# A change to a kernel

A Trainium2 kernel in Tile for eight cores. Each change is traced through the code before it is run; then its result is given, and at the end why.

## The kernel

This version passes the check below.

~~~python
import numpy as np
import ml_dtypes
import concourse.bass as bass
import concourse.tile as tile
from concourse import mybir
from concourse.kernels.custom_comms.mesh import tile_mesh_allgather_device
F32 = mybir.dt.float32
BF16 = mybir.dt.bfloat16
ACTF = mybir.ActivationFunctionType
OP = mybir.AluOpType
AX = mybir.AxisListType
GROUPS = [list(range(8))]
EPS = 1e-5
CAP = 640.0
def input_shard_spec():
    return {}
def _tables():
    bf = ml_dtypes.bfloat16
    slopes = 0.5 ** np.arange(16, dtype=np.float64)
    idx = np.arange(128)
    eye = np.eye(128)
    upper = (idx[:, None] < idx[None, :]).astype(np.float64)
    center = eye - 1.0 / 128.0
    sq = np.concatenate([eye, upper, np.ones((128, 128)), center], axis=1).astype(bf)
    dec = np.exp(-slopes[None, :, None] * np.abs(idx[:, None, None] - idx[None, None, :]))
    dec = dec.reshape(128, 2048).astype(bf)
    fq = np.stack([np.exp(-slopes[None, :] * (128 - idx[:, None])), np.exp(-slopes[None, :] * idx[:, None])], axis=2)
    mask = (((idx[:, None] % 32) // 8) == np.arange(4)[None, :]) / np.sqrt(8.0)
    stat = np.concatenate([fq.reshape(128, 32), mask], axis=1).astype(np.float32)
    per = np.zeros((8, 128, 224 + 16), np.float32)
    for c in range(8):
        f = np.zeros((128, 7, 16, 2))
        for t in range(1, 8):
            if c + t < 8:
                f[:, t - 1, :, 0] = np.exp(-slopes[None, :] * (128 * (t - 1) + idx[:, None]))
            else:
                f[:, t - 1, :, 1] = np.exp(-slopes[None, :] * (128 * (8 - t) - idx[:, None]))
        per[c, :, :224] = f.reshape(128, 224)
        before = (np.arange(8) < c).astype(np.float32)
        per[c, :, 224:232] = before
        per[c, :, 232:240] = 1.0
    return sq, dec, stat, per
def kernel(tc, ins, outs):
    nc = tc.nc
    out = outs[0]
    ins = {k: v[:] for k, v in ins.items()}
    x = ins["L0_attn_x"]
    sq_np, dec_np, stat_np, per_np = _tables()
    sq_d = nc.inline_tensor(sq_np, name="tab_sq")
    dec_d = nc.inline_tensor(dec_np, name="tab_dec")
    stat_d = nc.inline_tensor(stat_np, name="tab_stat")
    per_d = nc.inline_tensor(per_np, name="tab_per")
    pid = nc.sync.partition_id()
    with (
        nc.allow_non_contiguous_dma("small vectors"),
        nc.allow_low_precision("bf16 matmul operands"),
        tc.sbuf_pool(name="const", bufs=1) as cp,
        tc.sbuf_pool(name="work", bufs=2) as wp,
        tc.sbuf_pool(name="probs", bufs=3) as pp,
        tc.psum_pool(name="ps_s", bufs=2) as ps_s,
        tc.psum_pool(name="ps_a", bufs=1) as ps_a,
        tc.psum_pool(name="ps_m", bufs=3) as ps_m,
    ):
        def ct(shape, dt, name):
            return cp.tile(shape, dt, name=name)
        def mt(shape, dt, name):
            return ps_m.tile(shape, dt, name=name, tag="m")
        qw_n = ct([128, 3, 128], BF16, "qw_n")
        nc.scalar.dma_start(out=qw_n[:], in_=ins["L0_attn_qkv_w"].rearrange("(a p) d -> p a d", p=128))
        sq = ct([128, 512], BF16, "sq")
        nc.scalar.dma_start(out=sq[:], in_=sq_d[:])
        ident, upper, ones, center = (sq[:, i * 128:(i + 1) * 128] for i in range(4))
        xn = []
        for t in range(8):
            xt_ = ct([128, 2, 128], BF16, f"xn{t}")
            off = ((pid + t) % 8) * 128
            nc.sync.dma_start(out=xt_[:], in_=x[:, bass.ds(off, 128), :].rearrange("b p d -> p b d"))
            xn.append(xt_)
        stat = ct([128, 36], F32, "stat")
        nc.gpsimd.dma_start(out=stat[:], in_=stat_d[:])
        rows = ct([8, 128], BF16, "rows")
        nc.gpsimd.memset(rows[:], 0.0)
        qb = ins["L0_attn_qkv_b"].rearrange("(h e d) -> e h d", e=3, d=8)
        nc.gpsimd.dma_start(out=rows[0:1, :].rearrange("p (h d) -> p h d", d=8), in_=qb[0:1])
        nc.gpsimd.dma_start(out=rows[1:2, :].rearrange("p (h d) -> p h d", d=8), in_=qb[2:3])
        for r, nm in enumerate(["L0_ffn_ln1_weight", "L0_ffn_ln1_bias", "L0_ffn_ln2_weight", "L0_ffn_ln2_bias"]):
            nc.gpsimd.dma_start(out=rows[2 + r:3 + r, :], in_=ins[nm].unsqueeze(0))
        orow = ct([1, 128], BF16, "orow")
        nc.gpsimd.dma_start(out=orow[:], in_=ins["L0_attn_out_b"].unsqueeze(0))
        per = ct([128, 240], F32, "per")
        nc.sync.dma_start(out=per[:], in_=per_d[bass.ds(pid, 1)].rearrange("o p f -> (o p) f"))
        dec = ct([128, 2, 1024], BF16, "dec")
        nc.scalar.dma_start(out=dec[:].rearrange("p a f -> p (a f)"), in_=dec_d[:])
        ow_n = ct([128, 128], BF16, "ow_n")
        nc.sync.dma_start(out=ow_n[:], in_=ins["L0_attn_out_w"])
        w2_n = ct([128, 2, 128], BF16, "w2_n")
        nc.sync.dma_start(out=w2_n[:], in_=ins["L0_ffn_qkv_weight"].rearrange("(a p) d -> p a d", p=128))
        pw_n = ct([128, 128], BF16, "pw_n")
        nc.sync.dma_start(out=pw_n[:], in_=ins["L0_ffn_proj_weight"])
        rw_b = ct([128, 8], BF16, "rw_b")
        nc.sync.dma_start(out=rw_b[:], in_=ins["L0_ffn_router_weight"])
        m1 = ct([128, 8, 512], BF16, "m1")
        nc.sync.dma_start(out=m1[:], in_=ins["L0_ffn_moe_w1"].rearrange("e d f -> d e f"))
        m2 = ct([128, 8, 4, 128], BF16, "m2")
        nc.sync.dma_start(out=m2[:], in_=ins["L0_ffn_moe_w2"].rearrange("e (c p) d -> p e c d", p=128))
        fq = stat[:, 0:32].rearrange("p (h s) -> p h s", s=2)
        mask4 = stat[:, 32:36]
        ftab = per[:, 0:224].rearrange("p (t h s) -> p t h s", t=7, h=16)
        mhalf = ct([128, 1], F32, "mhalf")
        nc.gpsimd.memset(mhalf[:], -0.5)
        ps = mt([128, 3, 128], BF16, "ps_qw")
        for a in range(3):
            nc.tensor.transpose(ps[:, a, :], qw_n[:, a, :], ident)
        wT = ct([128, 3, 16, 8], BF16, "wT")
        nc.vector.tensor_copy(wT[:], ps[:].rearrange("p a c -> p (a c)").rearrange("p (h e d) -> p e h d", e=3, d=8))
        wqT, wkT, wvT = (wT[:, i].rearrange("p h d -> p (h d)") for i in range(3))
        psr = mt([128, 8], BF16, "ps_rows")
        nc.tensor.transpose(psr[:], rows[:], ident[0:8, 0:8])
        cols = ct([128, 8], F32, "cols")
        nc.vector.tensor_copy(cols[:], psr[:])
        bq, bv, l1w, l1b, l2w, l2b = (cols[:, i:i + 1] for i in range(6))
        xT = [ct([128, 2, 128], BF16, f"xT{t}") for t in range(8)]
        kT = [ct([128, 2, 128], BF16, f"kT{t}") for t in range(8)]
        qx = [ct([128, 4, 128], BF16, f"qx{b}") for b in range(2)]
        v0 = [ct([128, 16, 9], BF16, f"v0{b}") for b in range(2)]
        vv = [[ct([128, 16, 2, 9], BF16, f"vv{b}_{t}") for t in range(1, 8)] for b in range(2)]
        for b in range(2):
            nc.gpsimd.memset(v0[b][:, :, 8:9], 1.0)
            for t in range(1, 8):
                nc.gpsimd.tensor_copy(vv[b][t - 1][:, :, :, 8:9], ftab[:, t - 1].unsqueeze(3))
        def prep(t):
            p1 = mt([128, 2, 128], BF16, "ps_xt")
            for b in range(2):
                nc.tensor.transpose(p1[:, b, :], xn[t][:, b, :], ident)
            nc.vector.tensor_copy(xT[t][:], p1[:])
            p2 = mt([128, 2, 128], F32, "ps_k")
            nc.tensor.matmul(p2[:].rearrange("p b n -> p (b n)"), wkT, xT[t][:].rearrange("p b n -> p (b n)"), start=True, stop=True)
            nc.vector.tensor_copy(kT[t][:], p2[:])
            if t == 0:
                p3 = mt([128, 2, 128], F32, "ps_q")
                nc.tensor.matmul(p3[:].rearrange("p b n -> p (b n)"), wqT, xT[0][:].rearrange("p b n -> p (b n)"), start=True, stop=True)
                for b in range(2):
                    for s in range(4):
                        nc.vector.tensor_scalar(qx[b][:, s, :], p3[:, b, :], bq, mask4[:, s:s + 1], op0=OP.add, op1=OP.mult)
            p4 = mt([128, 2, 16, 8], F32, "ps_v")
            for b in range(2):
                nc.tensor.matmul(p4[:, b].rearrange("p h d -> p (h d)"), xT[t][:, b, :], wvT, start=True, stop=True)
            for b in range(2):
                if t == 0:
                    nc.vector.tensor_copy(v0[b][:, :, 0:8], p4[:, b])
                else:
                    nc.vector.tensor_tensor(
                        vv[b][t - 1][:, :, :, 0:8],
                        p4[:, b].unsqueeze(2).broadcast_to([128, 16, 2, 8]),
                        ftab[:, t - 1].unsqueeze(3).broadcast_to([128, 16, 2, 8]),
                        op=OP.mult)
        def scores(b, t):
            for g in range(2):
                sp = ps_s.tile([128, 2, 512], F32, name="sp", tag="s")
                for rr in range(2):
                    r = 2 * g + rr
                    nc.tensor.matmul(sp[:, rr, :], kT[t][32 * r:32 * r + 32, b, :],
                                     qx[b][32 * r:32 * r + 32].rearrange("p s n -> p (s n)"), start=True, stop=True)
                pr = pp.tile([128, 8, 128], BF16, name="pr", tag="pr")
                nc.scalar.activation(pr[:].rearrange("p h n -> p (h n)"), sp[:].rearrange("p r n -> p (r n)"), ACTF.Exp)
                if t == 0:
                    pd = wp.tile([128, 8, 128], BF16, name="pd", tag="pd")
                    nc.vector.tensor_mul(pd[:].rearrange("p h n -> p (h n)"), pr[:].rearrange("p h n -> p (h n)"), dec[:, g, :])
                    pr = pd
                for hh in range(8):
                    h = 8 * g + hh
                    if t == 0:
                        nc.tensor.matmul(acc[b][:, h, 18:27], pr[:, hh, :], v0[b][:, h, :], start=(h == 0), stop=(h == 15), skip_group_check=True)
                    else:
                        nc.tensor.matmul(acc[b][:, h, 0:18], pr[:, hh, :], vv[b][t - 1][:, h].rearrange("p s d -> p (s d)"), start=False, stop=(t == 7), skip_group_check=True)
        acc = {}
        def finish_attn(b):
            t1 = wp.tile([128, 16, 2, 9], F32, name="t1", tag="t1")
            nc.vector.tensor_tensor(t1[:], acc[b][:, :, 0:18].rearrange("p h (s d) -> p h s d", s=2),
                                    fq.unsqueeze(3).broadcast_to([128, 16, 2, 9]), op=OP.mult)
            t2 = wp.tile([128, 16, 9], F32, name="t2", tag="t2")
            nc.vector.tensor_add(t2[:], t1[:, :, 0, :], acc[b][:, :, 18:27])
            nc.vector.tensor_add(t2[:], t2[:], t1[:, :, 1, :])
            rc = wp.tile([128, 16, 1], F32, name="rc", tag="rc")
            nc.vector.reciprocal(rc[:], t2[:, :, 8:9])
            o = wp.tile([128, 16, 8], BF16, name="o", tag="o")
            nc.vector.tensor_tensor(o[:], t2[:, :, 0:8], rc[:].broadcast_to([128, 16, 8]), op=OP.mult)
            return o
        def transpose_sb(src, dt, idt, name, evac=None):
            p = mt([128, 128], dt, "ps_" + name)
            nc.tensor.transpose(p[:], src, idt)
            return p
        late = {}
        def late_weights():
            p = mt([128, 4, 128], BF16, "ps_lw")
            nc.tensor.transpose(p[:, 0, :], ow_n[:], ident)
            nc.tensor.transpose(p[:, 1, :], pw_n[:], ident)
            nc.tensor.transpose(p[:, 2, :], w2_n[:, 0, :], ident)
            nc.tensor.transpose(p[:, 3, :], w2_n[:, 1, :], ident)
            lw = ct([128, 4, 128], BF16, "lw")
            nc.vector.tensor_copy(lw[:], p[:])
            late["woT"], late["wpT"] = lw[:, 0, :], lw[:, 1, :]
            w2T = lw[:, 2:4, :].rearrange("p a c -> p (a c)")
            w2s = ct([128, 256], BF16, "w2s")
            nc.vector.tensor_scalar(w2s[:], w2T, l1w, None, op0=OP.mult)
            pc = mt([128, 256], F32, "ps_c")
            nc.tensor.matmul(pc[:], center, w2s[:], start=True, stop=True)
            w2c = ct([128, 256], BF16, "w2c")
            nc.vector.tensor_copy(w2c[:], pc[:])
            late["w2c"] = w2c
            bb = ct([128, 128], BF16, "bb")
            nc.vector.tensor_copy(bb[:], l1b.broadcast_to([128, 128]))
            pb = mt([128, 256], F32, "ps_b")
            nc.tensor.matmul(pb[:], bb[:], w2T, start=True, stop=True)
            b2 = ct([128, 256], F32, "b2")
            nc.vector.tensor_copy(b2[:], pb[:])
            late["b2"] = b2
            bvb = ct([128, 1], BF16, "bvb")
            nc.vector.tensor_copy(bvb[:], bv)
            pt = mt([1, 128], F32, "ps_t")
            nc.tensor.matmul(pt[:], bvb[:], lw[:, 0, :], start=True, stop=True)
            bt = ct([1, 128], BF16, "bt")
            nc.vector.tensor_tensor(bt[:], pt[:], orow[:], op=OP.add)
            late["bt"] = bt
            rwf = ct([128, 8], F32, "rwf")
            nc.vector.tensor_copy(rwf[:], rw_b[:])
            late["rw"] = rwf
            idf = ct([128, 128], F32, "idf")
            nc.vector.tensor_copy(idf[:], ident)
            late["idf"] = idf
        def stats(src, name, two=False):
            st = wp.tile([128, 6], F32, name="st", tag="st")
            nc.vector.bn_stats(st[:], src)
            mv = wp.tile([128, 2], F32, name="mv", tag="mv" + name)
            nc.vector.bn_aggr(mv[:], st[:])
            n = 2 if two else 1
            ve = wp.tile([128, n], F32, name="ve", tag="ve" + name)
            if two:
                nc.vector.tensor_scalar(ve[:, 1:2], mv[:, 1:2], 1.0 + EPS, EPS * EPS, op0=OP.mult, op1=OP.add)
            nc.vector.tensor_scalar(ve[:, 0:1], mv[:, 1:2], EPS, None, op0=OP.add)
            rs = wp.tile([128, n], F32, name="rs", tag="rs" + name)
            nc.gpsimd.tensor_tensor(rs[:], ve[:], mhalf[:].broadcast_to([128, n]), op=OP.pow)
            return mv, rs
        st_ = {0: {}, 1: {}}
        def post_attn(b, o):
            S = st_[b]
            p = transpose_sb(o[:].rearrange("p h d -> p (h d)"), BF16, ident, "oT")
            oT = wp.tile([128, 128], BF16, name="oT", tag="oT")
            nc.vector.tensor_copy(oT[:], p[:])
            xo = xT[0][:, b, :]
            py = mt([128, 128], F32, "ps_y")
            nc.tensor.matmul(py[:], oT[:], late["woT"], start=True, stop=False)
            nc.tensor.matmul(py[:], xo, ident, start=False, stop=False)
            nc.tensor.matmul(py[:], ones[0:1, :], late["bt"][:], start=False, stop=True)
            pyT = mt([128, 128], F32, "ps_yT")
            nc.tensor.matmul(pyT[:], late["woT"], oT[:], start=True, stop=False)
            nc.tensor.matmul(pyT[:], ident, xo, start=False, stop=False)
            nc.tensor.matmul(pyT[:], late["bt"][:], ones[0:1, :], start=False, stop=True)
            yT = wp.tile([128, 128], BF16, name="yT", tag="yT")
            nc.vector.tensor_copy(yT[:], pyT[:])
            mv, rs = stats(py[:], "a", two=True)
            x1 = ct([128, 128], F32, f"x1_{b}")
            nc.vector.tensor_scalar(x1[:], py[:], mv[:, 0:1], rs[:, 0:1], op0=OP.subtract, op1=OP.mult)
            pq = mt([128, 256], F32, "ps_q2")
            nc.tensor.matmul(pq[:], yT[:], late["w2c"][:], start=True, stop=True)
            q2 = ct([128, 8, 4, 8], F32, f"q2_{b}")
            nc.vector.scalar_tensor_tensor(q2[:].rearrange("p g e d -> p (g e d)"), pq[:], rs[:, 1:2], late["b2"][:], op0=OP.mult, op1=OP.add)
            S["x1"], S["q2"] = x1, q2
            o2 = wp.tile([128, 8, 2, 8], BF16, name="o2", tag="o2")
            if b == 0:
                nc.vector.tensor_copy(o2[:], q2[:, :, 3:4, :].broadcast_to([128, 8, 2, 8]))
            else:
                a = st_[0]["q2"]
                dk = wp.tile([128, 8, 1, 8], F32, name="dk", tag="dk")
                nc.vector.tensor_sub(dk[:], q2[:, :, 2:3, :], a[:, :, 2:3, :])
                pr2 = wp.tile([128, 8, 2, 8], F32, name="pr2", tag="pr2")
                nc.vector.tensor_tensor(pr2[:], q2[:, :, 0:2, :], dk[:].broadcast_to([128, 8, 2, 8]), op=OP.mult)
                d = wp.tile([128, 8, 2], F32, name="d", tag="d")
                nc.vector.tensor_reduce(d[:], pr2[:], axis=AX.X, op=OP.add)
                th = wp.tile([128, 8, 2], F32, name="th", tag="th")
                nc.scalar.activation(th[:], d[:], ACTF.Tanh, scale=float(0.5 / np.sqrt(8.0)))
                p1 = wp.tile([128, 8, 2], F32, name="p1", tag="p1")
                nc.vector.tensor_scalar(p1[:], th[:], 0.5, 0.5, op0=OP.mult, op1=OP.add)
                dv = wp.tile([128, 8, 1, 8], F32, name="dv", tag="dv")
                nc.vector.tensor_sub(dv[:], q2[:, :, 3:4, :], a[:, :, 3:4, :])
                tm = wp.tile([128, 8, 2, 8], F32, name="tm", tag="tm")
                nc.vector.tensor_tensor(tm[:], dv[:].broadcast_to([128, 8, 2, 8]), p1[:].unsqueeze(3).broadcast_to([128, 8, 2, 8]), op=OP.mult)
                nc.vector.tensor_tensor(o2[:], tm[:], a[:, :, 3:4, :].broadcast_to([128, 8, 2, 8]), op=OP.add)
            p = transpose_sb(o2[:].rearrange("p g j d -> p (g j d)"), BF16, ident, "o2T")
            o2T = wp.tile([128, 128], BF16, name="o2T", tag="o2T")
            nc.vector.tensor_copy(o2T[:], p[:])
            ph = mt([128, 128], F32, "ps_h")
            nc.tensor.matmul(ph[:], o2T[:], late["wpT"], start=True, stop=True)
            hh = ct([128, 128], F32, f"hh_{b}")
            nc.vector.tensor_add(hh[:], ph[:], x1[:])
            base = ct([128, 128], F32, f"base_{b}")
            nc.gpsimd.tensor_tensor(base[:], hh[:], x1[:], op=OP.add)
            S["base"] = base
            mv, rs = stats(hh[:], "b")
            z = wp.tile([128, 128], F32, name="z", tag="z")
            nc.vector.tensor_scalar(z[:], hh[:], mv[:, 0:1], rs[:, 0:1], op0=OP.subtract, op1=OP.mult)
            p = transpose_sb(z[:], F32, late["idf"][:], "zT")
            x2 = ct([128, 128], BF16, f"x2_{b}")
            nc.vector.tensor_scalar(x2[:], p[:], l2w, l2b, op0=OP.mult, op1=OP.add)
            x2f = wp.tile([128, 128], F32, name="x2f", tag="x2f")
            nc.vector.tensor_scalar(x2f[:], p[:], l2w, l2b, op0=OP.mult, op1=OP.add)
            S["x2"] = x2
            pl = mt([128, 8], F32, "ps_l")
            nc.tensor.matmul(pl[:], x2f[:], late["rw"][:], start=True, stop=True)
            lg = wp.tile([128, 8], F32, name="lg", tag="lg")
            nc.vector.tensor_copy(lg[:], pl[:])
            mx = wp.tile([128, 8], F32, name="mx", tag="mx")
            nc.vector.max(mx[:], lg[:])
            ng = wp.tile([128, 1], F32, name="ng", tag="ng")
            nc.vector.tensor_scalar(ng[:], mx[:, 0:1], mx[:, 1:2], -0.5, op0=OP.add, op1=OP.mult)
            tw = wp.tile([128, 8], F32, name="tw", tag="tw")
            nc.scalar.activation(tw[:], lg[:], ACTF.Tanh, bias=ng[:])
            sel = ct([128, 8], F32, f"sel_{b}")
            nc.vector.tensor_scalar(sel[:], lg[:], mx[:, 1:2], None, op0=OP.is_ge)
            selb = ct([128, 8], BF16, f"selb_{b}")
            nc.vector.tensor_copy(selb[:], sel[:])
            w = ct([128, 8], F32, f"w_{b}")
            nc.vector.tensor_scalar(w[:], tw[:], 0.5, 0.5, op0=OP.mult, op1=OP.add)
            nc.vector.tensor_mul(w[:], w[:], sel[:])
            S["w"] = w
            pc = mt([128, 2, 8], F32, "ps_cnt")
            nc.tensor.matmul(pc[:, 0, :], upper, selb[:], start=True, stop=True)
            nc.tensor.matmul(pc[:, 1, :], ones, selb[:], start=True, stop=True)
            cnt = ct([128, 8], BF16, f"cnt_{b}")
            nc.vector.tensor_copy(cnt[:], pc[:, 1, :])
            pos = ct([128, 8], F32, f"pos_{b}")
            nc.vector.tensor_copy(pos[:], pc[:, 0, :])
            every = ct([128, 8, 8], BF16, f"every_{b}")
            tile_mesh_allgather_device(tc, every[:], cnt[:], "R p f -> S p R f", replica_groups=GROUPS)
            S["pos"], S["every"] = pos, every
        def rank_sum(every, m, name):
            tmp = wp.tile([128, 8, 8], F32, name="rtmp", tag="rtmp")
            nc.vector.tensor_tensor(tmp[:], every[:].rearrange("p r e -> p e r"), m.unsqueeze(1).broadcast_to([128, 8, 8]), op=OP.mult)
            r = wp.tile([128, 8], F32, name=name, tag=name)
            nc.vector.tensor_reduce(r[:], tmp[:], axis=AX.X, op=OP.add)
            return r
        def weights(b):
            S = st_[b]
            pos = S["pos"]
            before, allr = per[:, 224:232], per[:, 232:240]
            r0 = rank_sum(S["every"], before, "r0")
            pf = wp.tile([128, 8], F32, name="pf", tag="pf")
            nc.vector.tensor_add(pf[:], pos[:], r0[:])
            if b == 1:
                r1 = rank_sum(st_[0]["every"], allr, "r1")
                nc.vector.tensor_add(pf[:], pf[:], r1[:])
            wk = ct([128, 8], F32, f"wk_{b}")
            kp = wp.tile([128, 8], F32, name="kp", tag="kp")
            nc.vector.tensor_scalar(kp[:], pf[:], CAP, None, op0=OP.is_lt)
            nc.vector.tensor_mul(wk[:], kp[:], S["w"][:])
            S["wk"] = wk
        fin = ct([128, 2, 128], BF16, "fin")
        def moe(b):
            S = st_[b]
            am = ct([128, 128], F32, f"am_{b}")
            acts = []
            for e2 in range(4):
                g = ps_s.tile([128, 2, 4, 128], F32, name="g", tag="s")
                for j in range(2):
                    for c in range(4):
                        nc.tensor.matmul(g[:, j, c, :], m1[:, 2 * e2 + j, 128 * c:128 * c + 128], S["x2"][:], start=True, stop=True)
                ac = pp.tile([128, 2, 4, 128], BF16, name="ac", tag="ac")
                nc.scalar.activation(ac[:].rearrange("p j c n -> p (j c n)"), g[:].rearrange("p j c n -> p (j c n)"), ACTF.Gelu)
                acts.append(ac)
                p = mt([128, 2, 128], F32, "ps_e")
                for j in range(2):
                    for c in range(4):
                        nc.tensor.matmul(p[:, j, :], ac[:, j, c, :], m2[:, 2 * e2 + j, c, :], start=(c == 0), stop=(c == 3))
                for j in range(2):
                    e = 2 * e2 + j
                    prev = S["base"] if e == 0 else am
                    nc.vector.scalar_tensor_tensor(am[:], p[:, j, :], S["wk"][:, e:e + 1], prev[:], op0=OP.mult, op1=OP.add)
            mv, rs = stats(am[:], "c")
            nc.vector.tensor_scalar(fin[:, b, :], am[:], mv[:, 0:1], rs[:, 0:1], op0=OP.subtract, op1=OP.mult)
        prep(0)
        acc[0] = ps_a.tile([128, 16, 27], F32, name="acc0", tag="acc")
        for t in range(8):
            if t < 7:
                prep(t + 1)
            scores(0, t)
        late_weights()
        o = finish_attn(0)
        acc[1] = ps_a.tile([128, 16, 27], F32, name="acc1", tag="acc")
        post_attn(0, o)
        for t in range(8):
            scores(1, t)
        o = finish_attn(1)
        post_attn(1, o)
        weights(0)
        moe(0)
        weights(1)
        moe(1)
        gat = ct([128, 8, 2, 128], BF16, "gat")
        tile_mesh_allgather_device(tc, gat[:].rearrange("p r s d -> p r (s d)"), fin[:].rearrange("p s d -> p (s d)"), "R p f -> S p R f", replica_groups=GROUPS)
        for b, eng in ((0, nc.sync), (1, nc.scalar)):
            eng.dma_start(out=out[b].rearrange("(r p) d -> p r d", p=128), in_=gat[:, :, b, :])
~~~

## The check

Each version is built for the chip and then run in the instruction-level simulator with its race detector on. The run must end, and the outputs must be finite and agree with the reference within bounds. A version can fail by a data race, a semaphore race, a deadlock, NaN or inf, wrong values, a read of memory that it has not written, or a refusal by the build. The simulator fills memory that was never written with NaN and refuses most reads of bytes that still belong to an earlier tile. Tile gives a tile its slot at its first write; tiles of one tag take their slots in the order in which the code first writes them, while other ready work may be reordered; a deadlock over slots is found when the kernel is built.

## Change 1, to the kernel above

~~~diff
--- before.py
+++ after.py
@@ -14,6 +14,10 @@
 CAP = 640.0
 def input_shard_spec():
     return {}
+def _slots(c):
+    pair = (c & 4) | ((c & 2) ^ 2)
+    quad = (c & 4) ^ 4
+    return [c, c ^ 1, pair, pair + 1, quad, quad + 1, quad + 2, quad + 3]
 def _tables():
     bf = ml_dtypes.bfloat16
     slopes = 0.5 ** np.arange(16, dtype=np.float64)
@@ -21,31 +25,31 @@
     eye = np.eye(128)
     upper = (idx[:, None] < idx[None, :]).astype(np.float64)
     center = eye - 1.0 / 128.0
-    sq = np.concatenate([eye, upper, np.ones((128, 128)), center], axis=1).astype(bf)
+    head = ((idx[:, None] // 8) == np.arange(16)[None, :]).astype(np.float64)
+    first = np.concatenate([eye, head], axis=1).astype(bf)
+    sq = np.concatenate([upper, np.ones((128, 128)), center], axis=1).astype(bf)
     dec = np.exp(-slopes[None, :, None] * np.abs(idx[:, None, None] - idx[None, None, :]))
     dec = dec.reshape(128, 2048).astype(bf)
     fq = np.stack([np.exp(-slopes[None, :] * (128 - idx[:, None])), np.exp(-slopes[None, :] * idx[:, None])], axis=2)
-    mask = (((idx[:, None] % 32) // 8) == np.arange(4)[None, :]) / np.sqrt(8.0)
-    stat = np.concatenate([fq.reshape(128, 32), mask], axis=1).astype(np.float32)
-    per = np.zeros((8, 128, 224 + 16), np.float32)
+    stat = fq.reshape(128, 32).astype(np.float32)
+    per = np.zeros((8, 128, 224 + 8), np.float32)
     for c in range(8):
         f = np.zeros((128, 7, 16, 2))
-        for t in range(1, 8):
-            if c + t < 8:
-                f[:, t - 1, :, 0] = np.exp(-slopes[None, :] * (128 * (t - 1) + idx[:, None]))
+        for t, j in enumerate(_slots(c)[1:]):
+            if j > c:
+                f[:, t, :, 0] = np.exp(-slopes[None, :] * (128 * (j - c - 1) + idx[:, None]))
             else:
-                f[:, t - 1, :, 1] = np.exp(-slopes[None, :] * (128 * (8 - t) - idx[:, None]))
+                f[:, t, :, 1] = np.exp(-slopes[None, :] * (128 * (c - j) - idx[:, None]))
         per[c, :, :224] = f.reshape(128, 224)
-        before = (np.arange(8) < c).astype(np.float32)
-        per[c, :, 224:232] = before
-        per[c, :, 232:240] = 1.0
-    return sq, dec, stat, per
+        per[c, :, 224:232] = (np.arange(8) < c).astype(np.float32)
+    return first, sq, dec, stat, per
 def kernel(tc, ins, outs):
     nc = tc.nc
     out = outs[0]
     ins = {k: v[:] for k, v in ins.items()}
     x = ins["L0_attn_x"]
-    sq_np, dec_np, stat_np, per_np = _tables()
+    first_np, sq_np, dec_np, stat_np, per_np = _tables()
+    first_d = nc.inline_tensor(first_np, name="tab_first")
     sq_d = nc.inline_tensor(sq_np, name="tab_sq")
     dec_d = nc.inline_tensor(dec_np, name="tab_dec")
     stat_d = nc.inline_tensor(stat_np, name="tab_stat")
@@ -56,41 +60,51 @@
         nc.allow_low_precision("bf16 matmul operands"),
         tc.sbuf_pool(name="const", bufs=1) as cp,
         tc.sbuf_pool(name="work", bufs=2) as wp,
-        tc.sbuf_pool(name="probs", bufs=3) as pp,
+        tc.sbuf_pool(name="probs", bufs=4) as pp,
         tc.psum_pool(name="ps_s", bufs=2) as ps_s,
-        tc.psum_pool(name="ps_a", bufs=1) as ps_a,
-        tc.psum_pool(name="ps_m", bufs=3) as ps_m,
+        tc.psum_pool(name="ps_a", bufs=2) as ps_a,
+        tc.psum_pool(name="ps_m", bufs=2) as ps_m,
     ):
         def ct(shape, dt, name):
             return cp.tile(shape, dt, name=name)
         def mt(shape, dt, name):
             return ps_m.tile(shape, dt, name=name, tag="m")
+        first = ct([128, 144], BF16, "first")
+        nc.scalar.dma_start(out=first[:], in_=first_d[:])
+        ident, head = first[:, 0:128], first[:, 128:144]
         qw_n = ct([128, 3, 128], BF16, "qw_n")
         nc.scalar.dma_start(out=qw_n[:], in_=ins["L0_attn_qkv_w"].rearrange("(a p) d -> p a d", p=128))
-        sq = ct([128, 512], BF16, "sq")
-        nc.scalar.dma_start(out=sq[:], in_=sq_d[:])
-        ident, upper, ones, center = (sq[:, i * 128:(i + 1) * 128] for i in range(4))
-        xn = []
-        for t in range(8):
-            xt_ = ct([128, 2, 128], BF16, f"xn{t}")
-            off = ((pid + t) % 8) * 128
-            nc.sync.dma_start(out=xt_[:], in_=x[:, bass.ds(off, 128), :].rearrange("b p d -> p b d"))
-            xn.append(xt_)
-        stat = ct([128, 36], F32, "stat")
+        qbr = ct([1, 16, 3, 8], BF16, "qbr")
+        nc.scalar.dma_start(out=qbr[:].rearrange("p h e d -> p (h e d)"), in_=ins["L0_attn_qkv_b"].unsqueeze(0))
+        qbp = ct([1, 3, 16, 8], BF16, "qbp")
+        nc.gpsimd.tensor_copy(qbp[:], qbr[:].rearrange("p h e d -> p e h d"))
+        c2 = (pid & 4) + 2 - (pid & 2)
+        c4 = 4 - (pid & 4)
+        c1 = (pid & 6) + 1 - (pid & 1)
+        xn0 = ct([128, 2, 128], BF16, "xn0")
+        nc.sync.dma_start(out=xn0[:], in_=x[:, bass.ds(pid * 128, 128), :].rearrange("b p d -> p b d"))
+        xn1 = ct([128, 2, 128], BF16, "xn1")
+        nc.sync.dma_start(out=xn1[:], in_=x[:, bass.ds(c1 * 128, 128), :].rearrange("b p d -> p b d"))
+        per = ct([128, 232], F32, "per")
+        nc.sync.dma_start(out=per[:], in_=per_d[bass.ds(pid, 1)].rearrange("o p f -> (o p) f"))
+        xn2 = [ct([128, 2, 128], BF16, f"xn2{b}") for b in range(2)]
+        xn4 = [ct([128, 4, 128], BF16, f"xn4{b}") for b in range(2)]
+        dec = ct([128, 2, 1024], BF16, "dec")
+        for b in range(2):
+            nc.sync.dma_start(out=xn2[b][:], in_=x[b, bass.ds(c2 * 128, 256), :].rearrange("(n p) d -> p n d", p=128))
+            nc.sync.dma_start(out=xn4[b][:], in_=x[b, bass.ds(c4 * 128, 512), :].rearrange("(n p) d -> p n d", p=128))
+            if b == 0:
+                nc.sync.dma_start(out=dec[:].rearrange("p a f -> p (a f)"), in_=dec_d[:])
+        stat = ct([128, 32], F32, "stat")
         nc.gpsimd.dma_start(out=stat[:], in_=stat_d[:])
-        rows = ct([8, 128], BF16, "rows")
-        nc.gpsimd.memset(rows[:], 0.0)
-        qb = ins["L0_attn_qkv_b"].rearrange("(h e d) -> e h d", e=3, d=8)
-        nc.gpsimd.dma_start(out=rows[0:1, :].rearrange("p (h d) -> p h d", d=8), in_=qb[0:1])
-        nc.gpsimd.dma_start(out=rows[1:2, :].rearrange("p (h d) -> p h d", d=8), in_=qb[2:3])
+        sq = ct([128, 384], BF16, "sq")
+        nc.gpsimd.dma_start(out=sq[:], in_=sq_d[:])
+        upper, ones, center = (sq[:, i * 128:(i + 1) * 128] for i in range(3))
+        rows = ct([4, 128], BF16, "rows")
         for r, nm in enumerate(["L0_ffn_ln1_weight", "L0_ffn_ln1_bias", "L0_ffn_ln2_weight", "L0_ffn_ln2_bias"]):
-            nc.gpsimd.dma_start(out=rows[2 + r:3 + r, :], in_=ins[nm].unsqueeze(0))
+            nc.gpsimd.dma_start(out=rows[r:r + 1, :], in_=ins[nm].unsqueeze(0))
         orow = ct([1, 128], BF16, "orow")
         nc.gpsimd.dma_start(out=orow[:], in_=ins["L0_attn_out_b"].unsqueeze(0))
-        per = ct([128, 240], F32, "per")
-        nc.sync.dma_start(out=per[:], in_=per_d[bass.ds(pid, 1)].rearrange("o p f -> (o p) f"))
-        dec = ct([128, 2, 1024], BF16, "dec")
-        nc.scalar.dma_start(out=dec[:].rearrange("p a f -> p (a f)"), in_=dec_d[:])
         ow_n = ct([128, 128], BF16, "ow_n")
         nc.sync.dma_start(out=ow_n[:], in_=ins["L0_attn_out_w"])
         w2_n = ct([128, 2, 128], BF16, "w2_n")
@@ -103,95 +117,132 @@
         nc.sync.dma_start(out=m1[:], in_=ins["L0_ffn_moe_w1"].rearrange("e d f -> d e f"))
         m2 = ct([128, 8, 4, 128], BF16, "m2")
         nc.sync.dma_start(out=m2[:], in_=ins["L0_ffn_moe_w2"].rearrange("e (c p) d -> p e c d", p=128))
-        fq = stat[:, 0:32].rearrange("p (h s) -> p h s", s=2)
-        mask4 = stat[:, 32:36]
+        fq = stat[:].rearrange("p (h s) -> p h s", s=2)
         ftab = per[:, 0:224].rearrange("p (t h s) -> p t h s", t=7, h=16)
+        before = per[:, 224:232]
         mhalf = ct([128, 1], F32, "mhalf")
         nc.gpsimd.memset(mhalf[:], -0.5)
+        one_row = ct([1, 128], BF16, "one_row")
+        nc.gpsimd.memset(one_row[:], 1.0)
         ps = mt([128, 3, 128], BF16, "ps_qw")
         for a in range(3):
             nc.tensor.transpose(ps[:, a, :], qw_n[:, a, :], ident)
         wT = ct([128, 3, 16, 8], BF16, "wT")
         nc.vector.tensor_copy(wT[:], ps[:].rearrange("p a c -> p (a c)").rearrange("p (h e d) -> p e h d", e=3, d=8))
         wqT, wkT, wvT = (wT[:, i].rearrange("p h d -> p (h d)") for i in range(3))
-        psr = mt([128, 8], BF16, "ps_rows")
-        nc.tensor.transpose(psr[:], rows[:], ident[0:8, 0:8])
-        cols = ct([128, 8], F32, "cols")
-        nc.vector.tensor_copy(cols[:], psr[:])
-        bq, bv, l1w, l1b, l2w, l2b = (cols[:, i:i + 1] for i in range(6))
-        xT = [ct([128, 2, 128], BF16, f"xT{t}") for t in range(8)]
-        kT = [ct([128, 2, 128], BF16, f"kT{t}") for t in range(8)]
-        qx = [ct([128, 4, 128], BF16, f"qx{b}") for b in range(2)]
+        hm = ct([128, 16, 128], BF16, "hm")
+        nc.vector.tensor_copy(hm[:, 0:8], head[:, 0:8].unsqueeze(2).broadcast_to([128, 8, 128]))
+        nc.gpsimd.tensor_copy(hm[:, 8:16], head[:, 8:16].unsqueeze(2).broadcast_to([128, 8, 128]))
+        xTo = [ct([128, 128], BF16, f"xTo{b}") for b in range(2)]
+        xTg = [{1: ct([128, 1, 128], BF16, f"xTa{b}"), 2: ct([128, 2, 128], BF16, f"xTb{b}"), 4: ct([128, 4, 128], BF16, f"xTc{b}")} for b in range(2)]
+        kTg = [{0: ct([128, 1, 128], BF16, f"kTo{b}"), 1: ct([128, 1, 128], BF16, f"kTa{b}"), 2: ct([128, 2, 128], BF16, f"kTb{b}"), 4: ct([128, 4, 128], BF16, f"kTc{b}")} for b in range(2)]
+        qx = [[ct([128, 8, 128], BF16, f"qx{b}{g}") for g in range(2)] for b in range(2)]
         v0 = [ct([128, 16, 9], BF16, f"v0{b}") for b in range(2)]
         vv = [[ct([128, 16, 2, 9], BF16, f"vv{b}_{t}") for t in range(1, 8)] for b in range(2)]
         for b in range(2):
             nc.gpsimd.memset(v0[b][:, :, 8:9], 1.0)
             for t in range(1, 8):
                 nc.gpsimd.tensor_copy(vv[b][t - 1][:, :, :, 8:9], ftab[:, t - 1].unsqueeze(3))
-        def prep(t):
-            p1 = mt([128, 2, 128], BF16, "ps_xt")
-            for b in range(2):
-                nc.tensor.transpose(p1[:, b, :], xn[t][:, b, :], ident)
-            nc.vector.tensor_copy(xT[t][:], p1[:])
-            p2 = mt([128, 2, 128], F32, "ps_k")
-            nc.tensor.matmul(p2[:].rearrange("p b n -> p (b n)"), wkT, xT[t][:].rearrange("p b n -> p (b n)"), start=True, stop=True)
-            nc.vector.tensor_copy(kT[t][:], p2[:])
-            if t == 0:
-                p3 = mt([128, 2, 128], F32, "ps_q")
-                nc.tensor.matmul(p3[:].rearrange("p b n -> p (b n)"), wqT, xT[0][:].rearrange("p b n -> p (b n)"), start=True, stop=True)
-                for b in range(2):
-                    for s in range(4):
-                        nc.vector.tensor_scalar(qx[b][:, s, :], p3[:, b, :], bq, mask4[:, s:s + 1], op0=OP.add, op1=OP.mult)
-            p4 = mt([128, 2, 16, 8], F32, "ps_v")
-            for b in range(2):
-                nc.tensor.matmul(p4[:, b].rearrange("p h d -> p (h d)"), xT[t][:, b, :], wvT, start=True, stop=True)
-            for b in range(2):
-                if t == 0:
-                    nc.vector.tensor_copy(v0[b][:, :, 0:8], p4[:, b])
+        def group(k):
+            return (0, 1) if k == 0 else (k, k)
+        def prep(b, k):
+            n = max(k, 1)
+            src = {0: xn0[:, b:b + 1, :], 1: xn1[:, b:b + 1, :], 2: xn2[b][:], 4: xn4[b][:]}[k]
+            p1 = mt([128, n, 128], BF16, "ps_xt")
+            for i in range(n):
+                nc.tensor.transpose(p1[:, i, :], src[:, i, :], ident)
+            dst = xTo[b][:].unsqueeze(1) if k == 0 else xTg[b][k][:]
+            nc.vector.tensor_copy(dst, p1[:])
+            p2 = mt([128, n, 128], F32, "ps_k")
+            nc.tensor.matmul(p2[:].rearrange("p n j -> p (n j)"), wkT, dst.rearrange("p n j -> p (n j)"), start=True, stop=True)
+            if k == 0:
+                p3 = mt([128, 128], F32, "ps_q")
+                nc.tensor.matmul(p3[:], wqT, xTo[b][:], start=True, stop=False)
+                nc.tensor.matmul(p3[:], qbp[:, 0].rearrange("p h d -> p (h d)"), one_row[:], start=False, stop=True)
+            nc.vector.tensor_copy(kTg[b][k][:], p2[:])
+            if k == 0:
+                qs = ct([128, 128], BF16, f"qs{b}")
+                if b == 0:
+                    nc.scalar.activation(qs[:], p3[:], ACTF.Identity, scale=float(1 / np.sqrt(8.0)))
                 else:
+                    nc.vector.tensor_scalar(qs[:], p3[:], float(1 / np.sqrt(8.0)), None, op0=OP.mult)
+                for g in range(2):
+                    nc.vector.tensor_tensor(qx[b][g][:], qs[:].unsqueeze(1).broadcast_to([128, 8, 128]), hm[:, 8 * g:8 * g + 8], op=OP.mult)
+        def prep_v(b, k):
+            n = max(k, 1)
+            dst = xTo[b][:].unsqueeze(1) if k == 0 else xTg[b][k][:]
+            p4 = mt([128, n, 16, 8], F32, "ps_v")
+            for i in range(n):
+                nc.tensor.matmul(p4[:, i].rearrange("p h d -> p (h d)"), dst[:, i, :], wvT, start=True, stop=True)
+            for i in range(n):
+                if k == 0:
+                    nc.vector.tensor_copy(v0[b][:, :, 0:8], p4[:, 0])
+                else:
+                    t = k + i
                     nc.vector.tensor_tensor(
                         vv[b][t - 1][:, :, :, 0:8],
-                        p4[:, b].unsqueeze(2).broadcast_to([128, 16, 2, 8]),
+                        p4[:, i].unsqueeze(2).broadcast_to([128, 16, 2, 8]),
                         ftab[:, t - 1].unsqueeze(3).broadcast_to([128, 16, 2, 8]),
                         op=OP.mult)
-        def scores(b, t):
-            for g in range(2):
-                sp = ps_s.tile([128, 2, 512], F32, name="sp", tag="s")
-                for rr in range(2):
-                    r = 2 * g + rr
-                    nc.tensor.matmul(sp[:, rr, :], kT[t][32 * r:32 * r + 32, b, :],
-                                     qx[b][32 * r:32 * r + 32].rearrange("p s n -> p (s n)"), start=True, stop=True)
-                pr = pp.tile([128, 8, 128], BF16, name="pr", tag="pr")
-                nc.scalar.activation(pr[:].rearrange("p h n -> p (h n)"), sp[:].rearrange("p r n -> p (r n)"), ACTF.Exp)
+        def kblock(b, t):
+            k = 0 if t == 0 else 1 if t == 1 else 2 if t < 4 else 4
+            return kTg[b][k][:, t - k if k else 0, :]
+        acc = {}
+        queue = []
+        def chunk(b, t, g):
+            sp = ps_s.tile([128, 2, 512], F32, name="sp", tag="s")
+            for j in range(2):
+                nc.tensor.matmul(sp[:, j, :], kblock(b, t), qx[b][g][:, 4 * j:4 * j + 4, :].rearrange("p s n -> p (s n)"), start=True, stop=True)
+            pr = pp.tile([128, 8, 128], BF16, name="pr", tag="pr")
+            nc.scalar.activation(pr[:].rearrange("p h n -> p (h n)"), sp[:].rearrange("p r n -> p (r n)"), ACTF.Exp)
+            if t == 0:
+                pd = wp.tile([128, 8, 128], BF16, name="pd", tag="pd")
+                nc.vector.tensor_mul(pd[:].rearrange("p h n -> p (h n)"), pr[:].rearrange("p h n -> p (h n)"), dec[:, g, :])
+                pr = pd
+            queue.append((b, t, g, pr))
+            while len(queue) > 2:
+                apply_v()
+        def apply_v():
+            b, t, g, pr = queue.pop(0)
+            if (b, g) not in acc:
+                acc[b, g] = ps_a.tile([128, 8, 27], F32, name=f"acc{b}{g}", tag="a")
+            for hh in range(8):
+                h = 8 * g + hh
                 if t == 0:
-                    pd = wp.tile([128, 8, 128], BF16, name="pd", tag="pd")
-                    nc.vector.tensor_mul(pd[:].rearrange("p h n -> p (h n)"), pr[:].rearrange("p h n -> p (h n)"), dec[:, g, :])
-                    pr = pd
-                for hh in range(8):
-                    h = 8 * g + hh
-                    if t == 0:
-                        nc.tensor.matmul(acc[b][:, h, 18:27], pr[:, hh, :], v0[b][:, h, :], start=(h == 0), stop=(h == 15), skip_group_check=True)
-                    else:
-                        nc.tensor.matmul(acc[b][:, h, 0:18], pr[:, hh, :], vv[b][t - 1][:, h].rearrange("p s d -> p (s d)"), start=False, stop=(t == 7), skip_group_check=True)
-        acc = {}
-        def finish_attn(b):
-            t1 = wp.tile([128, 16, 2, 9], F32, name="t1", tag="t1")
-            nc.vector.tensor_tensor(t1[:], acc[b][:, :, 0:18].rearrange("p h (s d) -> p h s d", s=2),
-                                    fq.unsqueeze(3).broadcast_to([128, 16, 2, 9]), op=OP.mult)
-            t2 = wp.tile([128, 16, 9], F32, name="t2", tag="t2")
-            nc.vector.tensor_add(t2[:], t1[:, :, 0, :], acc[b][:, :, 18:27])
+                    nc.tensor.matmul(acc[b, g][:, hh, 18:27], pr[:, hh, :], v0[b][:, h, :], start=(hh == 0), stop=(hh == 7), skip_group_check=True)
+                else:
+                    nc.tensor.matmul(acc[b, g][:, hh, 0:18], pr[:, hh, :], vv[b][t - 1][:, h].rearrange("p s d -> p (s d)"), start=False, stop=(t == 7), skip_group_check=True)
+        def flush():
+            while queue:
+                apply_v()
+        oo = {}
+        def finish_attn(b, g):
+            a = acc[b, g]
+            if g == 0:
+                oo[b] = ct([128, 16, 8], BF16, f"o{b}")
+            t1 = wp.tile([128, 8, 2, 9], F32, name="t1", tag="t1")
+            nc.vector.tensor_tensor(t1[:], a[:, :, 0:18].rearrange("p h (s d) -> p h s d", s=2),
+                                    fq[:, 8 * g:8 * g + 8].unsqueeze(3).broadcast_to([128, 8, 2, 9]), op=OP.mult)
+            t2 = wp.tile([128, 8, 9], F32, name="t2", tag="t2")
+            nc.vector.tensor_add(t2[:], t1[:, :, 0, :], a[:, :, 18:27])
             nc.vector.tensor_add(t2[:], t2[:], t1[:, :, 1, :])
-            rc = wp.tile([128, 16, 1], F32, name="rc", tag="rc")
+            rc = wp.tile([128, 8, 1], F32, name="rc", tag="rc")
             nc.vector.reciprocal(rc[:], t2[:, :, 8:9])
-            o = wp.tile([128, 16, 8], BF16, name="o", tag="o")
-            nc.vector.tensor_tensor(o[:], t2[:, :, 0:8], rc[:].broadcast_to([128, 16, 8]), op=OP.mult)
-            return o
+            nc.vector.tensor_tensor(oo[b][:, 8 * g:8 * g + 8, :], t2[:, :, 0:8], rc[:].broadcast_to([128, 8, 8]), op=OP.mult)
         def transpose_sb(src, dt, idt, name, evac=None):
             p = mt([128, 128], dt, "ps_" + name)
             nc.tensor.transpose(p[:], src, idt)
             return p
         late = {}
         def late_weights():
+            psr = mt([128, 4], BF16, "ps_rows")
+            nc.tensor.transpose(psr[:], rows[:], ident[0:4, 0:4])
+            cols = ct([128, 4], F32, "cols")
+            nc.vector.tensor_copy(cols[:], psr[:])
+            l1w, l1b, l2w, l2b = (cols[:, i:i + 1] for i in range(4))
+            late["l2w"], late["l2b"] = l2w, l2b
+            bvp = mt([128, 1], F32, "ps_bv")
+            nc.tensor.matmul(bvp[:], qbp[:, 2].rearrange("p h d -> p (h d)"), one_row[:, 0:1], start=True, stop=True)
             p = mt([128, 4, 128], BF16, "ps_lw")
             nc.tensor.transpose(p[:, 0, :], ow_n[:], ident)
             nc.tensor.transpose(p[:, 1, :], pw_n[:], ident)
@@ -216,7 +267,7 @@
             nc.vector.tensor_copy(b2[:], pb[:])
             late["b2"] = b2
             bvb = ct([128, 1], BF16, "bvb")
-            nc.vector.tensor_copy(bvb[:], bv)
+            nc.vector.tensor_copy(bvb[:], bvp[:])
             pt = mt([1, 128], F32, "ps_t")
             nc.tensor.matmul(pt[:], bvb[:], lw[:, 0, :], start=True, stop=True)
             bt = ct([1, 128], BF16, "bt")
@@ -242,25 +293,27 @@
             nc.gpsimd.tensor_tensor(rs[:], ve[:], mhalf[:].broadcast_to([128, n]), op=OP.pow)
             return mv, rs
         st_ = {0: {}, 1: {}}
-        def post_attn(b, o):
+        def pre_y(b):
+            py = mt([128, 2, 128], F32, "ps_y")
+            xo = xTo[b][:]
+            nc.tensor.matmul(py[:, 0, :], xo, ident, start=True, stop=False, skip_group_check=True)
+            nc.tensor.matmul(py[:, 0, :], ones[0:1, :], late["bt"][:], start=False, stop=False, skip_group_check=True)
+            nc.tensor.matmul(py[:, 1, :], ident, xo, start=False, stop=False, skip_group_check=True)
+            nc.tensor.matmul(py[:, 1, :], late["bt"][:], ones[0:1, :], start=False, stop=False, skip_group_check=True)
+            return py
+        def post_attn(b, pyy):
             S = st_[b]
-            p = transpose_sb(o[:].rearrange("p h d -> p (h d)"), BF16, ident, "oT")
+            p = transpose_sb(oo[b][:].rearrange("p h d -> p (h d)"), BF16, ident, "oT")
             oT = wp.tile([128, 128], BF16, name="oT", tag="oT")
             nc.vector.tensor_copy(oT[:], p[:])
-            xo = xT[0][:, b, :]
-            py = mt([128, 128], F32, "ps_y")
-            nc.tensor.matmul(py[:], oT[:], late["woT"], start=True, stop=False)
-            nc.tensor.matmul(py[:], xo, ident, start=False, stop=False)
-            nc.tensor.matmul(py[:], ones[0:1, :], late["bt"][:], start=False, stop=True)
-            pyT = mt([128, 128], F32, "ps_yT")
-            nc.tensor.matmul(pyT[:], late["woT"], oT[:], start=True, stop=False)
-            nc.tensor.matmul(pyT[:], ident, xo, start=False, stop=False)
-            nc.tensor.matmul(pyT[:], late["bt"][:], ones[0:1, :], start=False, stop=True)
+            nc.tensor.matmul(pyy[:, 1, :], late["woT"], oT[:], start=False, stop=True, skip_group_check=True)
+            nc.tensor.matmul(pyy[:, 0, :], oT[:], late["woT"], start=False, stop=True, skip_group_check=True)
+            py, pyT = pyy[:, 0, :], pyy[:, 1, :]
             yT = wp.tile([128, 128], BF16, name="yT", tag="yT")
-            nc.vector.tensor_copy(yT[:], pyT[:])
-            mv, rs = stats(py[:], "a", two=True)
+            nc.vector.tensor_copy(yT[:], pyT)
+            mv, rs = stats(py, "a", two=True)
             x1 = ct([128, 128], F32, f"x1_{b}")
-            nc.vector.tensor_scalar(x1[:], py[:], mv[:, 0:1], rs[:, 0:1], op0=OP.subtract, op1=OP.mult)
+            nc.vector.tensor_scalar(x1[:], py, mv[:, 0:1], rs[:, 0:1], op0=OP.subtract, op1=OP.mult)
             pq = mt([128, 256], F32, "ps_q2")
             nc.tensor.matmul(pq[:], yT[:], late["w2c"][:], start=True, stop=True)
             q2 = ct([128, 8, 4, 8], F32, f"q2_{b}")
@@ -279,13 +332,14 @@
                 nc.vector.tensor_reduce(d[:], pr2[:], axis=AX.X, op=OP.add)
                 th = wp.tile([128, 8, 2], F32, name="th", tag="th")
                 nc.scalar.activation(th[:], d[:], ACTF.Tanh, scale=float(0.5 / np.sqrt(8.0)))
-                p1 = wp.tile([128, 8, 2], F32, name="p1", tag="p1")
-                nc.vector.tensor_scalar(p1[:], th[:], 0.5, 0.5, op0=OP.mult, op1=OP.add)
-                dv = wp.tile([128, 8, 1, 8], F32, name="dv", tag="dv")
-                nc.vector.tensor_sub(dv[:], q2[:, :, 3:4, :], a[:, :, 3:4, :])
+                dvh = wp.tile([128, 8, 1, 8], F32, name="dvh", tag="dvh")
+                nc.vector.tensor_sub(dvh[:], q2[:, :, 3:4, :], a[:, :, 3:4, :])
+                nc.vector.tensor_scalar(dvh[:], dvh[:], 0.5, None, op0=OP.mult)
+                vm = wp.tile([128, 8, 1, 8], F32, name="vm", tag="vm")
+                nc.vector.tensor_add(vm[:], dvh[:], a[:, :, 3:4, :])
                 tm = wp.tile([128, 8, 2, 8], F32, name="tm", tag="tm")
-                nc.vector.tensor_tensor(tm[:], dv[:].broadcast_to([128, 8, 2, 8]), p1[:].unsqueeze(3).broadcast_to([128, 8, 2, 8]), op=OP.mult)
-                nc.vector.tensor_tensor(o2[:], tm[:], a[:, :, 3:4, :].broadcast_to([128, 8, 2, 8]), op=OP.add)
+                nc.vector.tensor_tensor(tm[:], dvh[:].broadcast_to([128, 8, 2, 8]), th[:].unsqueeze(3).broadcast_to([128, 8, 2, 8]), op=OP.mult)
+                nc.vector.tensor_tensor(o2[:], tm[:], vm[:].broadcast_to([128, 8, 2, 8]), op=OP.add)
             p = transpose_sb(o2[:].rearrange("p g j d -> p (g j d)"), BF16, ident, "o2T")
             o2T = wp.tile([128, 128], BF16, name="o2T", tag="o2T")
             nc.vector.tensor_copy(o2T[:], p[:])
@@ -301,9 +355,9 @@
             nc.vector.tensor_scalar(z[:], hh[:], mv[:, 0:1], rs[:, 0:1], op0=OP.subtract, op1=OP.mult)
             p = transpose_sb(z[:], F32, late["idf"][:], "zT")
             x2 = ct([128, 128], BF16, f"x2_{b}")
-            nc.vector.tensor_scalar(x2[:], p[:], l2w, l2b, op0=OP.mult, op1=OP.add)
+            nc.vector.tensor_scalar(x2[:], p[:], late["l2w"], late["l2b"], op0=OP.mult, op1=OP.add)
             x2f = wp.tile([128, 128], F32, name="x2f", tag="x2f")
-            nc.vector.tensor_scalar(x2f[:], p[:], l2w, l2b, op0=OP.mult, op1=OP.add)
+            nc.vector.tensor_scalar(x2f[:], p[:], late["l2w"], late["l2b"], op0=OP.mult, op1=OP.add)
             S["x2"] = x2
             pl = mt([128, 8], F32, "ps_l")
             nc.tensor.matmul(pl[:], x2f[:], late["rw"][:], start=True, stop=True)
@@ -334,6 +388,10 @@
             tile_mesh_allgather_device(tc, every[:], cnt[:], "R p f -> S p R f", replica_groups=GROUPS)
             S["pos"], S["every"] = pos, every
         def rank_sum(every, m, name):
+            if m is None:
+                r = wp.tile([128, 8], F32, name=name, tag=name)
+                nc.vector.tensor_reduce(r[:], every[:].rearrange("p r e -> p e r"), axis=AX.X, op=OP.add)
+                return r
             tmp = wp.tile([128, 8, 8], F32, name="rtmp", tag="rtmp")
             nc.vector.tensor_tensor(tmp[:], every[:].rearrange("p r e -> p e r"), m.unsqueeze(1).broadcast_to([128, 8, 8]), op=OP.mult)
             r = wp.tile([128, 8], F32, name=name, tag=name)
@@ -342,12 +400,11 @@
         def weights(b):
             S = st_[b]
             pos = S["pos"]
-            before, allr = per[:, 224:232], per[:, 232:240]
             r0 = rank_sum(S["every"], before, "r0")
             pf = wp.tile([128, 8], F32, name="pf", tag="pf")
             nc.vector.tensor_add(pf[:], pos[:], r0[:])
             if b == 1:
-                r1 = rank_sum(st_[0]["every"], allr, "r1")
+                r1 = rank_sum(st_[0]["every"], None, "r1")
                 nc.vector.tensor_add(pf[:], pf[:], r1[:])
             wk = ct([128, 8], F32, f"wk_{b}")
             kp = wp.tile([128, 8], F32, name="kp", tag="kp")
@@ -367,7 +424,7 @@
                 ac = pp.tile([128, 2, 4, 128], BF16, name="ac", tag="ac")
                 nc.scalar.activation(ac[:].rearrange("p j c n -> p (j c n)"), g[:].rearrange("p j c n -> p (j c n)"), ACTF.Gelu)
                 acts.append(ac)
-                p = mt([128, 2, 128], F32, "ps_e")
+                p = ps_a.tile([128, 2, 128], F32, name="ps_e", tag="a")
                 for j in range(2):
                     for c in range(4):
                         nc.tensor.matmul(p[:, j, :], ac[:, j, c, :], m2[:, 2 * e2 + j, c, :], start=(c == 0), stop=(c == 3))
@@ -377,20 +434,58 @@
                     nc.vector.scalar_tensor_tensor(am[:], p[:, j, :], S["wk"][:, e:e + 1], prev[:], op0=OP.mult, op1=OP.add)
             mv, rs = stats(am[:], "c")
             nc.vector.tensor_scalar(fin[:, b, :], am[:], mv[:, 0:1], rs[:, 0:1], op0=OP.subtract, op1=OP.mult)
-        prep(0)
-        acc[0] = ps_a.tile([128, 16, 27], F32, name="acc0", tag="acc")
+        prep(0, 0)
+        chunk(0, 0, 0)
+        chunk(0, 0, 1)
+        prep(0, 1)
+        prep_v(0, 0)
+        chunk(0, 1, 0)
+        prep_v(0, 1)
+        chunk(0, 1, 1)
+        prep(0, 2)
+        chunk(0, 2, 0)
+        prep_v(0, 2)
+        chunk(0, 2, 1)
+        chunk(0, 3, 0)
+        prep(0, 4)
+        chunk(0, 3, 1)
+        prep_v(0, 4)
+        chunk(0, 4, 0)
+        chunk(0, 4, 1)
+        late_weights()
+        chunk(0, 5, 0)
+        chunk(0, 5, 1)
+        prep(1, 0)
+        chunk(0, 6, 0)
+        prep_v(1, 0)
+        chunk(0, 6, 1)
+        prep(1, 1)
+        chunk(0, 7, 0)
+        prep_v(1, 1)
+        chunk(0, 7, 1)
+        chunk(1, 0, 0)
+        chunk(1, 1, 0)
+        finish_attn(0, 0)
+        prep(1, 2)
+        chunk(1, 2, 0)
+        finish_attn(0, 1)
+        prep_v(1, 2)
+        chunk(1, 3, 0)
+        prep(1, 4)
+        chunk(1, 4, 0)
+        prep_v(1, 4)
+        chunk(1, 5, 0)
+        chunk(1, 6, 0)
+        chunk(1, 7, 0)
+        py = pre_y(0)
+        post_attn(0, py)
         for t in range(8):
-            if t < 7:
-                prep(t + 1)
-            scores(0, t)
-        late_weights()
-        o = finish_attn(0)
-        acc[1] = ps_a.tile([128, 16, 27], F32, name="acc1", tag="acc")
-        post_attn(0, o)
-        for t in range(8):
-            scores(1, t)
-        o = finish_attn(1)
-        post_attn(1, o)
+            chunk(1, t, 1)
+        finish_attn(1, 0)
+        py = pre_y(1)
+        flush()
+        finish_attn(1, 1)
+        post_attn(1, py)
         weights(0)
         moe(0)
         weights(1)
~~~

### Trace

1. The hunks in order.
 - `_slots`: a new key-block order per core.
 - Tables: `first` is [128,144], `sq` [128,384], `stat` [128,32], `per` [8,128,232].
 - Pools: `probs` 3→4, `ps_a` 1→2, `ps_m` 3→2.
 - Loads: `qbr`/`qbp`, x blocks by `c1`, `c2`, `c4`, and `rows` with four rows.
 - Setup: `one_row`, `hm`, and per-batch `xTo`, `xTg`, `kTg`, `qx`.
 - Attention: `prep`, `prep_v`, `chunk`, `apply_v`, with a delay queue and `acc[b, g]` under tag "a".
 - `finish_attn` by half; `late_weights` with `psr`, `bvp`; `pre_y` with one bank for y and its transpose.
 - Blend algebra, `rank_sum` with `None`, `ps_e` moved to tag "a", new main order.

2. PSUM space. `sp` and `g` are 2·512·4 = 4096 B, two banks, times 2 = 4. `acc` is 8·27·4 = 864 B and `ps_e` 1024 B, one bank, times 2 = 2. The largest tag "m" tile is `ps_k` or `ps_v` at n=4, 2048 B, one bank, times 2 = 2. The sum is 8, all that the chip has; it fits.

3. Block order. For c=5: pair = 4|(0^2) = 6, quad = 0, so the slots are [5,4,6,7,0,1,2,3]. The loads give `c1` = 4+1-1 = 4, `c2` = 4+2-0 = 6, `c4` = 0. For c=2: slots [2,3,0,1,4,5,6,7] and loads c1 = 2+1-0 = 3, c2 = 0+2-2 = 0, c4 = 4. They agree. Could a dynamic slice exceed 1024 rows? Term by term the largest values are c1 = 7 (7·128+128 = 1024), c2 = 6 (768+256 = 1024), c4 = 4 (512+512 = 1024). Lows are 0. Whether the register expression accepts `&` is not printed.

4. Decay. For j>c the key-query distance is 128(j-c)+i-n = [128(j-c-1)+i] + [128-n], the table times `fq` slot 0. For j<c it is [128(c-j)-i]+n, slot 1. `enumerate` starts at 0 for slot 1, and is read as `ftab[:, t - 1]`; `prep_v` sets `t = k + i`, giving 1; 2,3; 4..7. `kblock` uses t-k. Consistent.

5. Queries. `p3` takes wqT·x with start=True, then a K=1 product of `qbp[:, 0]` and `one_row`, which adds the query bias. `qs` scales by 1/√8; `hm[:, h]` is 1 on partitions 8h..8h+7, so a full 128-row contraction keeps head h only. `sp[:, j, :]` covers heads 8g+4j..+3, N=512, one bank. `qbp[:, 2]` is the value bias, and `bvp` turns it into a column. `qbr` is moved to a HWDGE queue; the Trainium skill allows no cast there. Is its source bf16? The input dtypes are not printed, though x and every weight matrix already load into BF16 tiles from sync or scalar.

6. Queue and first reads of V. At most two entries remain after each `chunk`. (0,0,0) is applied inside chunk(0,1,0), after `prep_v(0, 0)`. (0,1,0) is applied in chunk(0,2,0), after `prep_v(0, 1)`. (0,2,0) in chunk(0,3,0), after `prep_v(0, 2)`. (0,4,0) in chunk(0,5,0), after `prep_v(0, 4)`. For b=1: (1,0,0) in chunk(1,2,0); (1,1,0) in chunk(1,3,0); (1,2,0) in chunk(1,4,0) after `prep_v(1, 2)`; (1,4,0) in chunk(1,6,0) after `prep_v(1, 4)`. Each `kTg` part is also written by `prep` before its first chunk. No read comes ahead of its writer.

7. Does `finish_attn` read an incomplete sum? (0,7,0) is popped in chunk(1,0,0) and (0,7,1) in chunk(1,1,0), both before `finish_attn(0, 0)`. chunk(1,2,0) then creates acc[1,0], whose slot frees on acc[0,0]'s reads, already written. acc[1,1] is created in chunk(1,2,1), after `finish_attn(0, 1)`. (1,7,0) pops in chunk(1,1,1), well before `finish_attn(1, 0)`; `flush()` drains (1,6,1) and (1,7,1) before `finish_attn(1, 1)`. `ps_e` follows those. No slot cycle on tag "a".

8. Tag "m" with two slots. In `prep` k=0: p1 is freed by the copy to `xTo`, p2 takes the other, p3 takes p1's; p2's copy waits on nothing later. In `late_weights`, `bvp` stays held until `bvb`, written after `pb`. Could that starve `pc`? psr frees after `cols`, the lw tile takes its slot and frees on `lw`, then pc, then pb pass through that same slot. Even if a slot held by `bvp` were demanded, the `bvb` copy depends on `bvp` alone and is ready work. In `post_attn`, `pyy` holds one slot while "oT" then "ps_q2" use the other; `pyy` frees at `x1`. In the second half `pre_y(1)` is followed only by tag "a" work until `post_attn`. No deadlock.

9. `probs`: at most three `pr` are live against four slots. `pd` has two slots; pd for (0,0,0) and (0,0,1) are consumed in chunks (0,1,0) and (0,1,1), long before b=1 asks.

10. Written bits. In `pre_y` the first matmul has `start=True`; by the Trainium skill's PSUM page it clears the bits of the whole bank on the written quadrants. The first write of `py[:, 1, :]` has start=False, finds clear bits and overwrites; later writes add. A start after it would damage the sum, but neither `pre_y` nor `post_attn` issues another one in that bank. Could the two first matmuls swap? Both need only `xTo` and `ident`, but they write the same bank of one tile, and Tile keeps two such TensorE instructions in the order written. `acc[b, g]`: the start at hh=0, t=0 clears; t=0 writes 18:27, t=1 first writes 0:18. The queue keeps t=0 before t=1. In `prep_v`, start per i clears finished single-matmul groups only; their data stays.

11. y equals x + bt + o·woT in `py[:, 0]`, and its transpose in `py[:, 1]`: `lhsT=woT, rhs=oT` gives that transpose. Readers on DVE follow both last matmuls.

12. Blend: dvh = dv/2, vm = dvh+a, o2 = dvh·th+vm = a+dv(0.5+0.5th). Equal to the old form. `rank_sum` with None reduces over ranks, as a mask of ones did.

13. New names. `rows` has all four rows written by DMA, so dropping the memset leaves no gap; the transpose uses `ident[0:4, 0:4]`. `head`, `ident` come from `first`; `upper`, `ones`, `center` from `sq`. Each `ct` name is distinct. GPSIMD touches only SBUF: `qbp`, `hm`, `one_row`. Each VectorE instruction in `finish_attn` has one PSUM input. SBUF growth is some 14 KiB, far from the limit.

14. Forecast: every dependence traced has its writer earlier in the code, the eight banks are filled exactly, and sums match. The riskiest new access is the start-less first write of `py[:, 1, :]`; the `start=True` matmul on `py[:, 0, :]` just before it closes it. The remaining doubt is the `&` on `pid` and the dtype of the bias. The version is expected to pass.

Verdict before the run: it passes the check (chance of passing: 82 in 100).

### Result

The version passed the check.

## Why change 1 passed

A near version read memory that it had not written, or went out of bounds:

~~~text
concourse.bass_interp.WorkerFailure: Worker process crashed during simulation: 1 (exit code 1), 2 (exit code 1), 3 (exit code 1), 4 (exit code 1), 5 (exit code 1), 6 (exit code 1), 7 (exit code 1), 8 (exit code 1)
Worker 1 raised RuntimeError: Attempt to read data for sbuf tensor v00_194 (id: 52) accessed memory that's partially uninitialized
(The other workers' errors are in this exception's `raised`, and on stderr.)
~~~

From that version to this one:

~~~diff
--- before.py
+++ after.py
@@ -189,4 +189,5 @@
             return kTg[b][k][:, t - k if k else 0, :]
         acc = {}
+        queue = []
         def chunk(b, t, g):
             sp = ps_s.tile([128, 2, 512], F32, name="sp", tag="s")
@@ -199,4 +200,9 @@
                 nc.vector.tensor_mul(pd[:].rearrange("p h n -> p (h n)"), pr[:].rearrange("p h n -> p (h n)"), dec[:, g, :])
                 pr = pd
+            queue.append((b, t, g, pr))
+            while len(queue) > 2:
+                apply_v()
+        def apply_v():
+            b, t, g, pr = queue.pop(0)
             if (b, g) not in acc:
                 acc[b, g] = ps_a.tile([128, 8, 27], F32, name=f"acc{b}{g}", tag="a")
@@ -207,4 +213,7 @@
                 else:
                     nc.tensor.matmul(acc[b, g][:, hh, 0:18], pr[:, hh, :], vv[b][t - 1][:, h].rearrange("p s d -> p (s d)"), start=False, stop=(t == 7), skip_group_check=True)
+        def flush():
+            while queue:
+                apply_v()
         oo = {}
         def finish_attn(b, g):
@@ -431,13 +440,13 @@
         prep(0, 1)
         prep_v(0, 0)
+        chunk(0, 1, 0)
         prep_v(0, 1)
-        chunk(0, 1, 0)
         chunk(0, 1, 1)
         prep(0, 2)
+        chunk(0, 2, 0)
         prep_v(0, 2)
-        chunk(0, 2, 0)
         chunk(0, 2, 1)
+        chunk(0, 3, 0)
         prep(0, 4)
-        chunk(0, 3, 0)
         chunk(0, 3, 1)
         prep_v(0, 4)
@@ -448,22 +457,22 @@
         chunk(0, 5, 1)
         prep(1, 0)
+        chunk(0, 6, 0)
         prep_v(1, 0)
-        chunk(0, 6, 0)
         chunk(0, 6, 1)
         prep(1, 1)
+        chunk(0, 7, 0)
         prep_v(1, 1)
-        chunk(0, 7, 0)
         chunk(0, 7, 1)
         chunk(1, 0, 0)
+        chunk(1, 1, 0)
         finish_attn(0, 0)
+        prep(1, 2)
+        chunk(1, 2, 0)
         finish_attn(0, 1)
-        chunk(1, 1, 0)
-        prep(1, 2)
         prep_v(1, 2)
-        chunk(1, 2, 0)
         chunk(1, 3, 0)
         prep(1, 4)
+        chunk(1, 4, 0)
         prep_v(1, 4)
-        chunk(1, 4, 0)
         chunk(1, 5, 0)
         chunk(1, 6, 0)
@@ -475,4 +484,5 @@
         finish_attn(1, 0)
         py = pre_y(1)
+        flush()
         finish_attn(1, 1)
         post_attn(1, py)
~~~

The place easiest to break is the first product with V. The main order calls `chunk(0, 0, 0)` and `chunk(0, 0, 1)` before `prep_v(0, 0)`. At t=0 the product reads `v0[b][:, h, :]`, nine columns: column 8 is set by `nc.gpsimd.memset(v0[b][:, :, 8:9], 1.0)`, while columns 0 to 7 are written only in `prep_v`.

The rule comes from the message and the check: a matmul may not read bytes not written by an earlier line in the code. In the near version `chunk` had no queue and issued those matmuls itself. Both t=0 chunks therefore came ahead of the write of `v0[0]`. The run stopped with tensor `v00_194` "partially uninitialized", which fits one written column in nine. The message does not name the reading instruction, but in the printed code the t=0 matmul is the only one that reads `v0`.

Here `queue.append((b, t, g, pr))` with `while len(queue) > 2:` delays each product by two chunks, except the last two, which `flush()` drains. Entry (0,0,0) is popped in `chunk(0, 1, 0)` and (0,0,1) in `chunk(0, 1, 1)`. `prep_v(0, 0)` stands before both. The first non-diagonal product, (0,1,0), is popped in `chunk(0, 2, 0)`, after `prep_v(0, 1)`, so the later chunks may move ahead of their own `prep_v`.

On a chip. No chip run of this version is shown, and a pass in the simulator leaves that open.

The trace in hindsight. The forecast was right. Step 6 decided it: it names the call in which the first product of each V group is popped, and for six of the eight the `prep_v` that stands before it. That delay is what the near version lacked.

Step 13 is false once. "Each VectorE instruction in `finish_attn` has one PSUM input": only the first two read `a`; the second add, the reciprocal and the last product read SBUF alone, so the bound is at most one. Its "some 14 KiB" is near enough: the printed shapes add 15,200 B per partition before padding, about 14.8 KiB, with the fourth slot of both `probs` tags, "pr" and "ac", counted.

Step 14 is false in "just before it": the `ones[0:1, :]` matmul stands between the start and the first write of `py[:, 1, :]`.

The pass settles that `pid & 4` builds and that the bias load is accepted. Step 5's dtype doubt rested on unprinted inputs.

To carry over. When a software pipeline moves a producer below the call that consumes it, count the queue depth and find, for each first entry, the call in which it is really popped; the producer must be written in the code before that call.
